# A change to a kernel

A Trainium2 kernel in raw Bass. Each change is traced through the code before it is run; then its result is given, and at the end why.

## The inputs

From the reference program:

~~~python
kernel_name = 'mk_hybrid_d1_jaxref_r8_c911b9'
~~~

The reference program's inputs, by name, type and shape:

~~~text
L0_attn_a_x: float32 [4, 512, 256]
L0_attn_a_norm_w: float32 [256]
L0_attn_a_in_proj_w: float32 [512, 256]
L0_attn_a_conv_w: float32 [4, 256, 256]
L0_attn_a_conv_b: float32 [256]
L0_attn_a_x_proj_w: float32 [96, 256]
L0_attn_a_dt_proj_w: float32 [256, 64]
L0_attn_a_dt_proj_b: float32 [256]
L0_attn_a_A_log: float32 [256, 16]
L0_attn_a_D: float32 [256]
L0_attn_a_out_proj_w: float32 [256, 256]
L0_attn_b_W_in: float32 [256, 1312]
L0_attn_b_A_log: float32 [64]
L0_attn_b_dt_bias: float32 [64]
L0_attn_b_B_norm_bias: float32 [1, 64]
L0_attn_b_C_norm_bias: float32 [1, 64]
L0_attn_b_W_out: float32 [512, 256]
L0_ffn_router_w: float32 [256, 8]
L0_ffn_router_b: float32 [8]
L0_ffn_expert_w: float32 [8, 256, 256]
L0_ffn_expert_b: float32 [8, 256]
L0_ffn_proj_w: float32 [256, 256]
L0_ffn_proj_b: float32 [256]
L0_ffn_norm_w: float32 [256]
~~~

## The kernel

This version passes the check below. Parts that the changes do not touch are left out, as marked.

~~~python
from contextlib import ExitStack
import concourse.bass as bass
import numpy as np
from concourse import mybir
F32 = mybir.dt.float32
BF16 = mybir.dt.bfloat16
F16 = mybir.dt.float16
ALU = mybir.AluOpType
ACT = mybir.ActivationFunctionType
AX = mybir.AxisListType.X
P = 128
NB = 4
T = 512
D = 256
KD = D // P
TB = T // P
NT = NB * TB
LN_EPS = 1e-5
class Chain:
    def __init__(self, eng, sem, per):
        self.eng, self.sem, self.per, self.base, self.k = eng, sem, per, 0, 0
# ... lines 22 to 37 left out
def phase_mamba(nc, x_res, ident, w, x_dram, load_later, bias, split):
    NS, R = 16, 64
# ... lines 40 to 42 left out
    with ExitStack() as ctx:
        def sb(name, shape, dt=F32):
            return ctx.enter_context(nc.sbuf_tensor("m_" + name, shape, dt))
        def ps(name, shape):
            return ctx.enter_context(nc.psum_tensor("m_" + name, shape, F32))
        def sem(name):
            return ctx.enter_context(nc.semaphore("m_" + name))
# ... lines 50 to 76 left out
        rest = sb("rest", [2 * 2 * NS, T])
# ... lines 78 to 93 left out
        front = [ps(f"front{j}", [P, T]) for j in range(2)]
        yps = ps("yps", [P, KD, T])
# ... lines 96 to 124 left out
        s_sz = sem("sz_ready")
# ... lines 126 to 141 left out
        s_g = sem("g_ready")
# ... lines 143 to 147 left out
        def is_first(b):
            return isinstance(b, int) and b == 0
# ... lines 150 to 152 left out
        def _(sp):
# ... lines 154 to 158 left out
            def rows(dst, src, sem):
# ... lines 160 to 177 left out
        def _(pool):
# ... lines 179 to 200 left out
            def residual(b, rows):
                pool.wait_ge(s_xn, b + 1)
                pool.wait_ge(s_h, b + 1)
                nc.gpsimd.tensor_tensor(rows, rows, xn[:], ALU.add).then_inc(s_res, 1)
# ... lines 205 to 223 left out
        def _(pe):
            def transposes(b):
                pe.wait_ge(s_h, b + 1)
                for k in range(KD):
                    if is_first(b):
                        pass
                    elif is_second(b):
                        pe.wait_ge(s_spin, b)
                        pe.wait_ge(s_sz, KD * b)
# ... lines 233 to 238 left out
            def in_proj(b, m, use, col, read, count):
                pe.wait_ge(s_hT, KD * (b + 1))
                pe.wait_ge(read, count)
# ... lines 242 to 267 left out
            def dt_proj(b):
                pe.wait_ge(s_dlow, b + 1)
                pe.wait_ge(s_sz, KD * b + 1)
# ... lines 271 to 305 left out
            def out_proj(b, fronts):
                pe.wait_ge(s_g, b + 1)
                pe.wait_ge(s_spin, fronts)
                pe.wait_ge(s_sz, KD * fronts)
# ... lines 310 to 356 left out
        def _(act):
# ... lines 358 to 364 left out
            def take_xc(b, k):
                act.wait_ge(s_full, full(b, XC + k))
                nc.scalar.activation(xc[:, k, CT - 1:], front[(XC + k) % 2][:], ACT.Copy).then_inc(s_xc, 1)
            def take_z(b, k):
                act.wait_ge(s_full, full(b, Z[k]))
                nc.scalar.activation(sz[:, b % 2, k, :], front[Z[k] % 2][:], ACT.Silu).then_inc(s_sz, 1)
# ... lines 371 to 376 left out
            def take_dlow(b):
                act.wait_ge(s_full, full(b, DBC))
                nc.scalar.activation(dlow[:], front[DBC % 2][0:R, :], ACT.Copy).then_inc(s_dlow, 1)
            def softplus(b):
                act.wait_ge(s_spin, b + 1)
                nc.scalar.activation(sp_e[:], sp_in[:], ACT.Exp).then_inc(s_spe, 1)
# ... lines 383 to 409 left out
            nc.scalar.activation(a_exp[:], a_log[:], ACT.Exp).then_inc(s_ae, 1)
# ... lines 411 to 416 left out
        def _(dve):
# ... lines 418 to 478 left out
            def gate(b):
# ... lines 480 to 485 left out
                dve.wait_ge(s_sz, KD * (b + 1))
                nc.vector.tensor_tensor(g, y2[:], sz[:, b % 2], ALU.mult).then_inc(s_g, 1)
            def add_output(b):
                dve.wait_ge(s_res, b + 1)
                for j in range(KD):
                    dve.wait_ge(s_o, KD * b + j + 1)
                    rows = x_res[:, bass.ds(TB * b + 2 * j, 2), :]
                    nc.vector.tensor_tensor(rows, rows, front[1 - j][:].rearrange("p (t d) -> p t d", t=2),
                                            ALU.add).then_inc(s_xo, 1)
# ... lines 495 to 543 left out
class FfnBiases:
    def __init__(self, nc, ctx, w):
# ... lines 546 to 550 left out
        self.loaded = ctx.enter_context(nc.semaphore("biases_loaded"))
# ... lines 552 to 585 left out
class FfnWeights:
    def __init__(self, nc, ctx, w, signals, kept, turn):
        E, EB = w["router_w"].shape[1], signals.EB
        self.w, self.signals, self.kept, self.turn = w, signals, kept, turn
        def sb(name, shape, dt=F32):
            return ctx.enter_context(nc.sbuf_tensor(f"f{turn}_{name}", shape, dt))
# ... lines 592 to 603 left out
class ExpertSplit:
    def __init__(self, nc, ctx, weights, scale, bias):
# ... lines 606 to 608 left out
        def sb(name, shape):
            return ctx.enter_context(nc.sbuf_tensor("split_" + name, shape, F32))
        def sem(name):
            return ctx.enter_context(nc.semaphore("split_" + name))
# ... lines 613 to 653 left out
        self.bank = bank
    def take_total(self, dve, bank):
        dve.wait_ge(self.s_sum, 1)
        self.nc.vector.tensor_reduce(self.total[:], bank[:, 0:self.NB_], AX, ALU.add).then_inc(self.s_step, 1)
# ... lines 658 to 686 left out
def phase_ffn(nc, x_res, ident, bias, weights, scale, load_now, tag):
# ... lines 688 to 694 left out
    with ExitStack() as ctx:
        def sb(name, shape, dt=F32):
            return ctx.enter_context(nc.sbuf_tensor(tag + name, shape, dt))
        def ps(name, shape):
            return ctx.enter_context(nc.psum_tensor(tag + name, shape, F32))
# ... lines 700 to 703 left out
        before = sb("before", [P, E, E])
# ... lines 705 to 714 left out
        zT = sb("zT", [P, 2, KD, P])
# ... lines 716 to 746 left out
        s_zT = sem("zT_ready")
# ... lines 748 to 761 left out
        s_y = sem("y_ready")
# ... lines 763 to 765 left out
        def is_first(t):
            return isinstance(t, int) and t == 0
# ... lines 768 to 811 left out
        def _(pe):
            def turn_z(tile, q):
                pe.wait_ge(s_z, tile + 1)
                if not is_first(tile):
                    pe.wait_ge(s_zT, tile)
# ... lines 817 to 819 left out
            def router(tile, q):
                pe.wait_ge(s_zT, tile + 1)
# ... lines 822 to 845 left out
            def project(tile, q):
                pe.wait_ge(s_cT, tile + 1)
                if not is_first(tile):
                    pe.wait_ge(s_y, tile)
# ... lines 850 to 880 left out
        def _(act):
            def take_zT(tile, q):
                act.wait_ge(s_zt, tile + 1)
                nc.scalar.activation(zh[:, q], zps[:], ACT.Copy, scale=scale.Z_UP)
                nc.scalar.activation(zT[:, q], zps[:], ACT.Copy).then_inc(s_zT, 1)
# ... lines 886 to 889 left out
            def silu(tile, q, j):
# ... lines 891 to 893 left out
                nc.scalar.activation(s[:, q, EB * j:EB * (j + 1), :].rearrange("p e n -> p (e n)"),
                                     hps[:, j, :], ACT.Silu, scale=scale.back[:]).then_inc(s_s, 1)
            def take_cT(tile, q):
                act.wait_ge(s_ct, tile + 1)
                nc.scalar.activation(cT[:, q], cps[:], ACT.Copy).then_inc(s_cT, 1)
            def square(tile, q):
                act.wait_ge(s_y, tile + 1)
# ... lines 901 to 927 left out
        def _(dve):
# ... lines 929 to 970 left out
            def rest_of_z(tile, q):
                dve.wait_ge(s_zT, tile + 1)
# ... lines 973 to 992 left out
            def add_input(tile, q, t):
                dve.wait_ge(s_o, tile + 1)
                nc.vector.tensor_tensor(y[:, q, :], ops[:], z[:, t, :], ALU.add).then_inc(s_y, 1)
            def finish(tile, q):
# ... lines 997 to 1001 left out
                nc.vector.tensor_tensor(x_res[:, tile, :], x_res[:, tile, :], o[:, q, :], ALU.add)
            def group(g, last):
# ... lines 1004 to 1008 left out
                for t in range(TB):
                    tile, q = TB * g + t, t % 2
                    ahead = not (last and t == TB - 1)
# ... lines 1012 to 1014 left out
                    if t == TB - 2 and not last:
# ... lines 1016 to 1029 left out
                if last:
# ... lines 1031 to 1047 left out
class SsdWeights:
    def __init__(self, nc, ctx, w):
        self.w = w
        H, DI, NS = w["A_log"].shape[0], w["W_out"].shape[0], w["B_norm_bias"].shape[1]
        self.w_in = ctx.enter_context(nc.sbuf_tensor("s_w_in", [P, KD, w["W_in"].shape[1]], F32))
        self.w_out = ctx.enter_context(nc.sbuf_tensor("s_w_out", [P, DI // P, D], F32))
        self.row = ctx.enter_context(nc.sbuf_tensor("s_row", [P, 2 * H + 2 * NS], F32))
        self.H, self.NS = H, NS
        self.loaded = ctx.enter_context(nc.semaphore("s_weights_loaded"))
        self.n_loads = 5 + KD
    def load(self, sp):
        w, row, H, NS, loaded = self.w, self.row, self.H, self.NS, self.loaded
        for n, name in enumerate(("A_log", "dt_bias")):
            sp.dma_start(row[:, n * H:(n + 1) * H], w[name].partition_broadcast(P)).then_inc(loaded, 16)
        for n, name in enumerate(("B_norm_bias", "C_norm_bias")):
            sp.dma_start(row[:, 2 * H + n * NS:2 * H + (n + 1) * NS],
# ... lines 1064 to 1067 left out
def phase_ssd(nc, x_res, ident, weights):
    w, w_in, w_out, row = weights.w, weights.w_in, weights.w_out, weights.row
    H = w["A_log"].shape[0]
    DI = w["W_out"].shape[0]
    HP = DI // H
    NS = w["B_norm_bias"].shape[1]
    NR = NS // 2
    Q = 32
    NC = P // Q
    NQ = P // Q
    HG = H // NQ
    NG = DI // P
    ST = NG
    REST = 2 * NS + 2 * H + NR
    BC, DT, LAM, TH = 0, 2 * NS, 2 * NS + H, 2 * NS + 2 * H
# ... lines 1083 to 1085 left out
    with ExitStack() as ctx:
        def sb(name, shape, dt=F32):
            return ctx.enter_context(nc.sbuf_tensor("s_" + name, shape, dt))
        def ps(name, shape):
            return ctx.enter_context(nc.psum_tensor("s_" + name, shape, F32))
        def sem(name):
            return ctx.enter_context(nc.semaphore("s_" + name))
        a_exp = sb("a_exp", [P, H])
        a_neg = sb("a_neg", [P, H])
        nbias = row[:, 2 * H:]
# ... lines 1096 to 1102 left out
        tri_c = sb("tri_c", [P, NC, Q])
        after = sb("after", [P, NC, Q])
        shift = sb("shift", [P, P])
        carry = sb("carry", [P, P])
        rep = sb("rep", [H, DI])
        in_chunk = sb("in_chunk", [P, NC])
        mask_rs = sb("mask_rs", [P, Q])
        mask_st = sb("mask_st", [P, Q])
# ... lines 1111 to 1116 left out
        zT = sb("zT", [P, KD, T])
        rest = sb("rest", [P, TB, REST])
        v = sb("v", [P, TB, H])
        vm = sb("vm", [P, TB, H])
        le = sb("le", [P, TB, H])
        dt = sb("dt", [P, TB, H])
        dtm = sb("dtm", [P, TB])
        th = sb("th", [P, TB, NR])
        pp = sb("pp", [P, TB, H])
        qq = v
        dA = sb("dA", [P, TB, H])
        dA2 = sb("dA2", [P, 2, TB, H])
# ... lines 1129 to 1133 left out
        kk = sb("kk", [P, TB, NR])
        arg = sb("arg", [P, TB, NR])
        aarg = kk
        sn = sb("sn", [P, TB, NR])
        cs = th
        rt = zn[:].rearrange("p t (i r) -> p (t i r)", r=NR).rearrange("p (k t a r) -> p k t a r", k=4, t=TB, a=2)
        br = sb("br", [P, TB, 2, NS])
        cbd = sb("cbd", [P, TB])
        bT = sb("bT", [P, T])
        cT = sb("cT", [P, 2, T])
        cbm = sb("cbm", [P, 2, T])
        bm = sb("bm", [P, 2, TB, NC, NS])
        gw = sb("gw", [P, 2, TB, H])
        ww = sb("ww", [P, 2, TB, H])
        dl = sb("dl", [P, 2, TB, H])
        xg = sb("xg", [P, 2, TB, DI])
        szT = sb("szT", [P, 2, NG, T])
        ecs = sb("ecs", [P, 2, NG, T])
        mst = sb("mst", [P, 2, H, Q])
        xbd = sb("xbd", [P, 2, NC, HG, NQ, HP])
        xw = sb("xw", [P, 2, DI])
        xdl = sb("xdl", [P, 2, DI])
        e = sb("e", [P, ST, NG, P])
        st = sb("st", [P, NG, 2 * NC, NS])
        pT = sb("pT", [P, NC // 2, DI])
        y = sb("y", [P, NG, P])
        y2 = sb("y2", [P, NG, P])
        strict = y2[:, 0, :].rearrange("p (c t) -> p c t", t=Q)
        gT = sb("gT", [P, NG, P])
# ... lines 1163 to 1173 stand in the diff
        s_ae = sem("a_exp_ready")
        s_var = sem("var_ready")
        s_pool = sem("pool_step")
        s_rstd = sem("rstd_ready")
        s_v = sem("vector_front_step")
        s_zn = sem("zn_ready")
        s_f = sem("front_full")
        s_zT = sem("zT_ready")
        s_rest = sem("rest_ready")
# ... lines 1183 to 1190 left out
        s_g = sem("g_ready")
# ... lines 1192 to 1195 left out
        s_xg = sem("xg_ready")
        s_hcs = sem("head_decay_ready")
        s_sz = sem("sz_ready")
        s_ecs = sem("ecs_ready")
# ... lines 1200 to 1202 left out
        s_prep = sem("x_scaled")
# ... lines 1204 to 1208 left out
        s_rs = sem("state_step")
# ... lines 1210 to 1213 left out
        s_t1 = sem("t1_ready")
        s_y = sem("y_ready")
# ... lines 1216 to 1222 left out
        ZT, RE, XP, CUM, QS, WC, BCT, CBT, HC, EC = 0, 2, 6, 11, 12, 13, 17, 18, 19, 20
        ZP = (10, 14, 15, 16)
        NF = 24
        was_read = ([(s_zT, KD, k + 1) for k in range(KD)] + [(s_rest, TB, t + 1) for t in range(TB)] +
                    [(s_xg, TB, t + 1) for t in range(TB)] + [(s_sz, NG, 1), (s_arg, 1, 1), (s_g, 1, 1), (s_dcs, 1, 1)] +
                    [(s_sz, NG, g + 1) for g in range(1, NG)] + [(s_bT, 4, 4), (s_cbm, 1, 1), (s_hcs, 1, 1)] +
                    [(s_ecs, NG, g + 1) for g in range(NG)])
        assert len(was_read) == NF
        block = ctx.enter_context(nc.Block())
        def is_first(n):
# ... lines 1233 to 1240 stand in the diff
        def _(pool):
            done = [0]
            def step(ins):
                done[0] += 1
                ins.then_inc(s_const, 1)
# ... lines 1246 to 1250 left out
            def scales(b):
                chain.begin(b)
                pool.wait_ge(s_var, b + 1)
                chain.link(nc.gpsimd.tensor_tensor(ve[:], mv[:, :, 1], eps[:], ALU.add))
                nc.gpsimd.tensor_tensor(rstd[:], ve[:], half[:, 0:TB], ALU.pow).then_inc(s_rstd, 1)
            def bc_scales(b):
                pool.wait_ge(s_bss, b + 1)
                chain.link(nc.gpsimd.tensor_tensor(bms[:], bss[:], per_ns[:], ALU.mult))
                chain.link(nc.gpsimd.tensor_tensor(bms[:], bms[:], rms_eps[:], ALU.add))
                nc.gpsimd.tensor_tensor(brr[:], bms[:], half[:], ALU.pow).then_inc(s_brr, 1)
            def spread_b(b):
                pool.wait_ge(s_br, b + 1)
                for t in range(TB):
                    ins = nc.gpsimd.tensor_tensor(bm[:, b % 2, t], bc_mid(br[:, t, 0, :], NC),
                                                  bc_last(in_chunk[:], NS), ALU.mult)
                ins.then_inc(s_bm, 1)
            def decay_operand(b, t):
                tile = TB * b + t
                pool.wait_ge(s_qq, b + 1)
                if not (isinstance(tile, int) and tile < 2):
                    pool.wait_ge(s_d, ST * tile - ST)
                nc.gpsimd.tensor_tensor(mst[:, t % 2], bc_last(dA2[:, b % 2, t, :], Q), bc_mid(mask_rs[:], H),
# ... lines 1273 to 1302 left out
            select(tri_c[:], ALU.is_ge, 0, [[Q, NC], [1, Q]], -1)
            select(tri_c[:], ALU.is_ge, 0, [[-Q, NC], [0, Q]], 1)
            select(after[:], ALU.is_gt, 0, [[-Q, NC], [-1, Q]], 1)
            select(after[:], ALU.is_gt, Q, [[Q, NC], [0, Q]], -1)
            select(shift[:], ALU.not_equal, 1, [[1, P]], -1, 1.0)
            select(carry[:], ALU.not_equal, 1 - P, [[1, P]], P, 1.0)
            select(in_chunk[:], ALU.is_ge, 0, [[-Q, NC]], 1)
            select(in_chunk[:], ALU.is_ge, Q - 1, [[Q, NC]], -1)
# ... lines 1311 to 1318 left out
            sequence(0, True)
            with pool.Fori(1, NB - 1) as b:
                sequence(b, True)
            sequence(NB - 1, False)
# ... lines 1323 to 1335 stand in the diff
                for t in range(TB):
                    mm = nc.tensor.transpose(bank[:, t * P:(t + 1) * P], zn[:, t, k * P:(k + 1) * P], ident[:])
                mm.then_inc(s_f, 1)
            def token_proj(b, t, use, cols):
                bank = claim(b, use)
                for k in range(KD):
                    mm = nc.tensor.matmul(bank[:, 0:cols.stop - cols.start], zT[:, k, t * P:(t + 1) * P],
                                          w_in[:, k, cols], start=(k == 0), stop=(k == KD - 1))
                mm.then_inc(s_f, 1)
            def project_rest(b, t):
                if t == 0:
                    pe.wait_ge(s_zT, KD * (b + 1))
                token_proj(b, t, RE + t, slice(2 * DI, 2 * DI + REST))
            def project_x(b, t):
                token_proj(b, t, XP + t, slice(DI, 2 * DI))
            def project_z(b, g):
                bank = claim(b, ZP[g])
                for k in range(KD):
                    mm = nc.tensor.matmul(bank[:], w_in[:, k, g * P:(g + 1) * P], zT[:, k, :],
                                          start=(k == 0), stop=(k == KD - 1))
                mm.then_inc(s_f, 1)
            def sum_angles(b):
                pe.wait_ge(s_qq, b + 1)
                cum = claim(b, CUM)[:, 0:TB * NR].rearrange("p (t n) -> p t n", t=TB)
                nc.tensor.matmul(cum, tri[:], th[:], start=True, stop=False, skip_group_check=True)
                for j in range(TB - 1):
                    mm = nc.tensor.matmul(cum[:, j + 1:, :], ones[:], bc_mid(th[:, j, :], TB - 1 - j),
                                          start=False, stop=(j == TB - 2), skip_group_check=True)
                mm.then_inc(s_f, 1)
            def next_token(b):
                nxt = claim(b, QS)[:, 0:TB * H].rearrange("p (t h) -> p t h", t=TB)
# ... lines 1367 to 1369 left out
            def following_decay(b):
                nc.tensor.matmul(claim(b, WC)[:, 0:TB * H], after[:].rearrange("p c t -> p (c t)"),
                                 dA[:].rearrange("p t h -> p (t h)"), start=True, stop=True).then_inc(s_f, 1)
            def turn_bc(b):
                pe.wait_ge(s_br, b + 1)
                bank = claim(b, BCT)
                for t in range(TB):
                    mm = nc.tensor.transpose(bank[:, t * P:(t + 1) * P], br[:, t].rearrange("p a n -> p (a n)"),
                                             ident[:])
                mm.then_inc(s_f, 1)
            def c_dot_b(b):
                pe.wait_ge(s_bT, 4 * (b + 1))
                bank = claim(b, CBT)
                for t in range(TB):
                    mm = nc.tensor.matmul(bank[:, t * P:(t + 1) * P], bT[:, t * P:(t + 1) * P],
# ... lines 1385 to 1387 left out
            def running_decay(b):
                bank = claim(b, HC)
                for t in range(TB):
                    mm = nc.tensor.matmul(bank[0:H, t * P:(t + 1) * P], dA[:, t, :],
# ... lines 1392 to 1394 left out
            def spread_decay(b, g):
                if g == 0:
                    pe.wait_ge(s_hcs, b + 1)
                nc.tensor.matmul(claim(b, EC + g)[:], rep[:, g * P:(g + 1) * P], bT[0:H, :], start=True,
# ... lines 1399 to 1410 left out
            def decays(tile, t, j):
# ... lines 1412 to 1414 left out
                if not (isinstance(step, int) and step < 2):
                    pe.wait_ge(s_e, step - 1)
                for i in range(NG):
                    hg = NG * j + i
                    mm = nc.tensor.matmul(dps[:, j % 2, i, :],
                                          mst[:, t % 2, hg * NQ:(hg + 1) * NQ, :].rearrange("p h s -> p (h s)"),
                                          tri_c[:].rearrange("p c t -> p (c t)"), start=(i == 0),
                                          stop=(i == NG - 1), skip_group_check=True)
# ... lines 1423 to 1438 stand in the diff
                mm.then_inc(s_Y, 1)
            def chunk_states(b, tile, t, pair):
                if pair == 0 and t == 0:
                    pe.wait_ge(s_bm, b + 1)
                if pair == 1 or not is_first(tile):
                    pe.wait_ge(s_rs, 2 * NC * (2 * tile + pair))
                for i in range(2):
                    g = 2 * pair + i
                    mm = nc.tensor.matmul(sps[:, i].rearrange("p c n -> p (c n)"), xw[:, t % 2, g * P:(g + 1) * P],
                                          bm[:, b % 2, t].rearrange("p c n -> p (c n)"), start=(i == 0),
                                          stop=(i == 1), skip_group_check=True)
# ... lines 1450 to 1462 stand in the diff
                    mm = nc.tensor.transpose(out[:, g * P:(g + 1) * P],
                                             st[:, g, slot:slot + 2, :].rearrange("p c n -> p (c n)"), ident[:])
                mm.then_inc(s_pt, 1)
            def earlier_chunks(b, tile, t):
                pe.wait_ge(s_pT, 2 * (tile + 1))
                for g in range(NG):
                    for pair in range(2):
                        at, n = t * P + pair * 2 * Q, 2 * Q
                        mm = nc.tensor.matmul(ops[:, g, pair * n:(pair + 1) * n], pT[:, pair, g * P:(g + 1) * P],
                                              cT[:, b % 2, at:at + n], start=(g == 0 and pair == 0),
                                              stop=(g == NG - 1 and pair == 1), skip_group_check=True)
                mm.then_inc(s_yo, 1)
            def tail(tile):
                pe.wait_ge(s_y2, tile + 1)
                for g in range(NG):
                    nc.tensor.matmul(mps[:, D:D + 1], y2[:, g, :], ones[:, 0:1], start=(g == 0), stop=(g == NG - 1))
                pe.wait_ge(s_gT, tile + 1)
                for g in range(NG):
                    mm = nc.tensor.matmul(mps[:, 0:D], gT[:, g, :], w_out[:, g, :], start=(g == 0),
                                          stop=(g == NG - 1))
                mm.then_inc(s_tail, 1)
            def sequence(b, ahead):
                for t in range(TB):
                    tile = TB * b + t
                    started = not (is_first(b) and t == 0)
                    for j in range(ST):
                        piece = [pieces.get((ST * t + j, i)) if ahead else None for i in range(2)]
                        if j + 1 < ST:
                            decays(tile, t, j + 1)
# ... lines 1492 to 1498 stand in the diff
                        if j == 1:
                            chunk_states(b, tile, t, 1)
                        if j >= 2:
# ... lines 1502 to 1511 stand in the diff
                        if piece[1]:
                            piece[1](b + 1)
                if not ahead:
                    earlier_tokens(tile, t, ST - 1)
# ... lines 1516 to 1525 left out
                sequence(b, True)
            sequence(NB - 1, False)
        @block.scalar
        def _(act):
# ... lines 1530 to 1541 stand in the diff
                nc.scalar.activation(vm[:], vm[:], ACT.Ln, bias=1.0).then_inc(s_vl, 1)
            def tanh(b):
                chain.begin(b)
                act.wait_ge(s_rest, TB * (b + 1))
# ... lines 1546 to 1552 stand in the diff
                chain.link(nc.scalar.activation(aarg[:], arg[:], ACT.Abs))
# ... lines 1554 to 1567 stand in the diff
                    nc.scalar.activation(cT[half_, b % 2, :].rearrange("p (c i t) -> p c i t", i=2, t=Q)[:, :, i],
                                         bank[NS:2 * NS, :].rearrange("p (c i t) -> p c i t", i=2, t=Q)[:, :, i],
# ... lines 1570 to 1579 stand in the diff
                      (5, 0): lambda b: (tanh(b), take_x(b, 0)), (5, 1): lambda b: take_x(b, 1),
                      (6, 0): exps, (6, 1): lambda b: take_x(b, 2), (7, 0): lambda b: take_x(b, 3),
                      (7, 1): lambda b: take_z(b, 0), (9, 0): chunk_decay,
                      (9, 1): lambda b: (trig(b), take_z(b, 1)),
                      (10, 0): lambda b: take_z(b, 2), (10, 1): lambda b: take_z(b, 3),
# ... lines 1585 to 1587 left out
            def decay(tile, j):
# ... lines 1589 to 1592 left out
                nc.scalar.activation(e[:, j].rearrange("p g t -> p (g t)"),
                                     dps[:, j % 2].rearrange("p g t -> p (g t)"), ACT.Exp).then_inc(s_e, 1)
            def take_prev(tile, pair):
                act.wait_ge(s_pt, 2 * tile + pair + 1)
                if pair == 0 and not is_first(tile):
                    act.wait_ge(s_yo, tile)
                src = (mps, ops[:].rearrange("p g t -> p (g t)"))[pair]
                nc.scalar.activation(pT[:, pair, :], src[:], ACT.Copy).then_inc(s_pT, 1)
            def square(tile):
                act.wait_ge(s_y, tile + 1)
# ... lines 1603 to 1622 left out
            nc.scalar.activation(a_exp[:], row[:, 0:H], ACT.Exp).then_inc(s_ae, 1)
# ... lines 1624 to 1632 left out
        def _(dve):
# ... lines 1634 to 1649 left out
            def raw(b):
                dve.wait_ge(s_rest, TB * (b + 1))
                chain.link(nc.vector.tensor_tensor(v[:], rest[:, :, DT:DT + H], bc_mid(row[:, H:2 * H], TB), ALU.add))
                nc.vector.tensor_scalar(vm[:], v[:], 30.0, None, ALU.min).then_inc(s_vm, 1)
                bc = rest[:, :, 0:2 * NS]
                chain.link(nc.vector.tensor_tensor(bsq[:].rearrange("p (t a) n -> p t (a n)", t=TB), bc, bc, ALU.mult))
                nc.vector.tensor_reduce(bss[:], bsq[:], AX, ALU.add).then_inc(s_bss, 1)
            def rates(b):
                dve.wait_ge(s_vl, b + 1)
                nc.vector.tensor_tensor(dt[:], v[:], vm[:], ALU.max)
                chain.link(nc.vector.tensor_scalar(le[:], le[:], 0.5, 0.5, ALU.mult, ALU.add))
                chain.link(nc.vector.tensor_scalar(dt[:], dt[:], 1e-4, 0.5, ALU.max, ALU.min))
                nc.vector.tensor_tensor(dA[:], dt[:], bc_mid(a_neg[:], TB), ALU.mult)
                nc.vector.tensor_reduce(dtm[:], dt[:], AX, ALU.add)
                chain.link(nc.vector.tensor_tensor(pp[:], dt[:], le[:], ALU.mult))
                nc.vector.tensor_scalar(dtm[:], dtm[:], -1.0 / H, None, ALU.mult)
                chain.link(nc.vector.tensor_copy(dA2[:, b % 2], dA[:]))
                nc.vector.tensor_tensor(th[:], rest[:, :, TH:TH + NR], bc_last(dtm[:], NR), ALU.mult)
                nc.vector.tensor_tensor(qq[:], dt[:], pp[:], ALU.subtract).then_inc(s_qq, 1)
                dve.wait_ge(s_brr, b + 1)
                chain.link(nc.vector.tensor_tensor(
                    bn, rest[:, :, 0:2 * NS].rearrange("p t (a n) -> p t a n", a=2),
                    brr[:].rearrange("p (t a) -> p t a", t=TB).unsqueeze(3).to_broadcast([P, TB, 2, NS]), ALU.mult))
                chain.link(nc.vector.tensor_tensor(
                    bn.rearrange("p t a n -> p t (a n)"), bn.rearrange("p t a n -> p t (a n)"),
# ... lines 1675 to 1681 stand in the diff
                chain.link(nc.vector.scalar_tensor_tensor(arg[:], kk[:], -TWO_PI_LO, arg[:], ALU.mult, ALU.add))
                nc.vector.tensor_scalar(arg[:], arg[:], 3.1415925, -3.1415925, ALU.min, ALU.max).then_inc(s_arg, 1)
# ... lines 1684 to 1690 stand in the diff
                cosb = cs[:].unsqueeze(2).to_broadcast([P, TB, 2, NR])
                sinb = sn[:].unsqueeze(2).to_broadcast([P, TB, 2, NR])
                nc.vector.tensor_tensor(rt[:, 0], x1, cosb, ALU.mult)
                nc.vector.tensor_tensor(rt[:, 1], x2, sinb, ALU.mult)
                nc.vector.tensor_tensor(rt[:, 2], x1, sinb, ALU.mult)
                chain.link(nc.vector.tensor_tensor(rt[:, 3], x2, cosb, ALU.mult))
                nc.vector.tensor_tensor(br[:, :, :, 0:NR], rt[:, 0], rt[:, 1], ALU.subtract)
                nc.vector.tensor_tensor(br[:, :, :, NR:], rt[:, 2], rt[:, 3], ALU.add).then_inc(s_br, 1)
                dve.wait_ge(s_br, b + 1)
                dve.wait_ge(s_dcs, b + 1)
                nc.vector.tensor_tensor(ww[:, b % 2], ww[:, b % 2], gw[:, b % 2], ALU.mult)
                chain.link(nc.vector.tensor_tensor(bsq[:, 0:TB, :], br[:, :, 0, :], br[:, :, 1, :], ALU.mult))
                chain.link(nc.vector.tensor_reduce(cbd[:], bsq[:, 0:TB, :], AX, ALU.add))
                nc.vector.tensor_tensor(dl[:, b % 2], pp[:], bc_last(cbd[:], H), ALU.mult).then_inc(s_front, 1)
            def mask_cb(b):
                dve.wait_ge(s_f, full(b, CBT))
                for c in range(NC):
                    rows = slice(c * Q, (c + 1) * Q)
# ... lines 1709 to 1715 stand in the diff
            def prepare(b, tile, t):
                if t == 0:
                    dve.wait_ge(s_front, b + 1)
                    dve.wait_ge(s_xg, TB * (b + 1))
                if not (isinstance(tile, int) and tile < 2):
                    dve.wait_ge(s_Y, ST * tile - ST)
                x = xg[:, b % 2, t, :].rearrange("p (h q) -> p h q", q=HP)
                for c in range(NC):
                    for i in range(NQ):
                        src = slice(c * Q, (c + 1) * Q)
                        nc.vector.tensor_tensor(
                            xbd[i * Q:(i + 1) * Q, t % 2, c, :, i, :],
                            x[src].rearrange("p (g i) q -> p i g q", i=NQ)[:, i],
                            heads(gw[src, b % 2, t, :].rearrange("p (g i) -> p i g", i=NQ)[:, i]), ALU.mult)
                nc.vector.tensor_tensor(xw[:, t % 2, :].rearrange("p (h q) -> p h q", q=HP), x,
                                        heads(ww[:, b % 2, t, :]), ALU.mult)
                nc.vector.tensor_tensor(xdl[:, t % 2, :].rearrange("p (h q) -> p h q", q=HP), x,
                                        heads(dl[:, b % 2, t, :]), ALU.mult).then_inc(s_prep, 1)
            def mask(b, tile, t, j):
# ... lines 1735 to 1737 left out
                nc.vector.tensor_tensor(e[:, j], e[:, j], bc_mid(cbm[:, b % 2, t * P:(t + 1) * P], NG),
                                        ALU.mult).then_inc(s_em, 1)
            def carry_states(b, tile, t, pair):
                if t == 0 and pair == 0:
# ... lines 1742 to 1745 left out
                    dve.wait_ge(s_ecs, NG * (b + 1))
                elif pair == 0:
                    dve.wait_ge(s_pt, 2 * tile)
                dve.wait_ge(s_S, 2 * tile + pair + 1)
                base = 4 * NC * tile + 2 * NC * pair
                for c in range(NC):
                    for i in range(2):
                        g, n = 2 * pair + i, 2 * c + i
                        if c > 0:
                            dve.wait_ge(s_rs, base + n - 1)
                        slot = NC * (t % 2) + c
                        at = t * P + c * Q + Q - 1
                        nc.vector.scalar_tensor_tensor(st[:, g, (slot + 1) % (2 * NC), :], st[:, g, slot, :],
                                                       ecs[:, b % 2, g, at:at + 1], sps[:, i, c, :], ALU.mult,
                                                       ALU.add).then_inc(s_rs, 1)
            def combine(b, tile, t):
                dve.wait_ge(s_yo, tile + 1)
                nc.vector.tensor_tensor(y[:], ops[:], ecs[:, b % 2, :, t * P:(t + 1) * P],
                                        ALU.mult).then_inc(s_t1, 1)
                dve.wait_ge(s_t1, tile + 1)
# ... lines 1766 to 1772 stand in the diff
            def mean_square(tile):
                dve.wait_ge(s_tail, tile + 1)
                nc.vector.tensor_scalar(ms[:], mps[:, D:D + 1], 1.0 / DI, RMS_EPS, ALU.mult, ALU.add).then_inc(s_ms, 1)
            def update(tile):
                dve.wait_ge(s_rr, tile + 1)
                nc.vector.scalar_tensor_tensor(x_res[:, tile, :], mps[:, 0:D], rr[:], x_res[:, tile, :], ALU.mult,
                                               ALU.add).then_inc(s_x, 1)
# ... lines 1780 to 1812 left out
            nc.vector.tensor_tensor(strict.rearrange("p c t -> p (c t)"), tri_c[:].rearrange("p c t -> p (c t)"),
                                    ident[:], ALU.subtract).then_inc(s_mask, 1)
            dve.wait_ge(s_mask, 1)
            nc.vector.tensor_reduce(mask_st[:], strict.rearrange("p c t -> p t c"), AX, ALU.add).then_inc(s_mask, 1)
            nc.vector.tensor_reduce(mask_rs[:], after[:].rearrange("p c t -> p t c"), AX, ALU.add).then_inc(s_mask, 1)
# ... lines 1818 to 1829 left out
def hybrid_block(nc, ins, kept, out):
    with ExitStack() as ctx:
        x_res = ctx.enter_context(nc.sbuf_tensor("x_res", [P, NT, D], F32))
        ident = ctx.enter_context(nc.sbuf_tensor("ident", [P, P], F32))
# ... lines 1834 to 1839 left out
        with ExitStack() as before_ffn2:
            ssd = SsdWeights(nc, before_ffn2, s)
            with ExitStack() as before_ssd:
# ... lines 1843 to 1846 left out
                with ExitStack() as first:
                    split = ExpertSplit(nc, first, ffn1, scale, bias)
                    phase_mamba(nc, x_res, ident, a, a["x"], load_later, bias, split)
                phase_ffn(nc, x_res, ident, bias, ffn1, scale, False, "f1_")
            phase_ssd(nc, x_res, ident, ssd)
        ffn2 = FfnWeights(nc, ctx, f, signals, kept, 2)
        phase_ffn(nc, x_res, ident, bias, ffn2, scale, True, "f2_")
# ... lines 1854 to 1860 left out
def kernel(**inputs):
# ... lines 1862 to 1867 left out
    for name, value in inputs.items():
        a = np.asarray(value)
        a = np.ascontiguousarray(a.T if name in _TURNED else a)
        arrays["in_" + name] = a
        aps[name] = nc.dram_tensor("in_" + name, a.shape, mb.dt.from_np(a.dtype), kind="ExternalInput").ap()
    out = nc.dram_tensor("out_x", (NB, T, D), F32, kind="ExternalOutput").ap()
# ... lines 1874 to 1878 left out
~~~

## The check

Each version is built for the chip and then run in the instruction-level simulator with its race detector on. The run must end, and the outputs must be finite and agree with the reference within bounds. A version can fail by a data race, a semaphore race, a deadlock, NaN or inf, wrong values, a read of memory that it has not written, or a refusal by the build. The simulator fills memory that was never written with NaN and refuses most reads of bytes that still belong to an earlier tile.

## Change 1, to the kernel above

~~~diff
--- before.py
+++ after.py
@@ -1163,11 +1163,11 @@
         ms = sb("ms", [P, 1])
         rr = sb("rr", [P, 1])
         dps = ps("dps", [P, 2, NG, P])
-        yps = ps("yps", [P, 2, NG, P])
+        yps = ps("yps", [P, NG, P])
         ops = ps("ops", [P, NG, P])
         sps = ps("sps", [P, 2, NC, NS])
         mps = ps("mps", [P, T])
-        fps = ps("fps", [P, T])
+        fps = [ps(f"fps{i}", [P, T]) for i in range(2)]
         s_half = sem("half_ready")
         s_const = sem("constants_ready")
         s_mask = sem("masks_ready")
@@ -1233,8 +1233,8 @@
             return isinstance(n, int) and n == 0
         def full(b, use):
             return b * NF + use + 1
-        def front(b, use):
-            return mps if is_first(b) and use % 2 else fps
+        def front(use):
+            return fps[use % 2]
         def heads(ap, n=HP):
             return bc_last(ap, n)
         @block.gpsimd
@@ -1323,13 +1323,12 @@
         @block.tensor
         def _(pe):
             def claim(b, use):
-                last = use - 2 if is_first(b) else use - 1
-                if last >= 0:
-                    read, per, count = was_read[last]
+                if use >= 2:
+                    read, per, count = was_read[use - 2]
                     pe.wait_ge(read, per * b + count)
                 elif not is_first(b):
                     pe.wait_ge(s_ecs, NG * b)
-                return front(b, use)
+                return front(use)
             def turn_zn(b, k):
                 pe.wait_ge(s_zn, b + 1)
                 bank = claim(b, ZT + k)
@@ -1423,16 +1422,16 @@
                 mm.then_inc(s_d, 1)
             def own_token(tile, t):
                 pe.wait_ge(s_prep, tile + 1)
-                if not (isinstance(tile, int) and tile < 2):
-                    pe.wait_ge(s_y, tile - 1)
+                if not is_first(tile):
+                    pe.wait_ge(s_y, tile)
                 for g in range(NG):
-                    nc.tensor.matmul(yps[:, t % 2, g, :], xdl[:, t % 2, g * P:(g + 1) * P], ident[:],
+                    nc.tensor.matmul(yps[:, g, :], xdl[:, t % 2, g * P:(g + 1) * P], ident[:],
                                      start=(g == 0), stop=False, skip_group_check=True)
             def earlier_tokens(tile, t, j):
                 pe.wait_ge(s_em, ST * tile + j + 1)
                 for i in range(NG):
                     for c in range(NC):
-                        mm = nc.tensor.matmul(yps[i * Q:(i + 1) * Q, t % 2, j, c * Q:(c + 1) * Q],
+                        mm = nc.tensor.matmul(yps[i * Q:(i + 1) * Q, j, c * Q:(c + 1) * Q],
                                               xbd[:, t % 2, c, NG * j + i].rearrange("p h q -> p (h q)"),
                                               e[:, j, i, c * Q:(c + 1) * Q], start=False,
                                               stop=(j == ST - 1 and c == NC - 1), skip_group_check=True)
@@ -1450,13 +1449,13 @@
                 mm.then_inc(s_S, 1)
             def turn_prev(tile, t, pair):
                 if pair == 0:
-                    pe.wait_ge(s_rs, 4 * NC * (tile + 1))
-                    if is_first(tile):
-                        pe.wait_ge(s_ecs, NG)
+                    pe.wait_ge(s_rs, 4 * NC * tile + 2 * NC + 2)
                     if not (isinstance(tile, int) and tile < 2):
                         pe.wait_ge(s_x, tile - 1)
-                elif not is_first(tile):
-                    pe.wait_ge(s_t1, tile)
+                else:
+                    pe.wait_ge(s_rs, 4 * NC * (tile + 1))
+                    if not is_first(tile):
+                        pe.wait_ge(s_t1, tile)
                 out = (mps, ops[:].rearrange("p g t -> p (g t)"))[pair]
                 slot = NC * (t % 2) + 2 * pair
                 for g in range(NG):
@@ -1492,7 +1491,6 @@
                         elif t + 1 < TB or ahead:
                             decays(tile + 1, (t + 1) % TB, 0)
                         if j == 0:
-                            own_token(tile, t)
                             chunk_states(b, tile, t, 0)
                             if started:
                                 earlier_chunks(b if t else b - 1, tile - 1, (t - 1) % TB)
@@ -1502,10 +1500,14 @@
                             turn_prev(tile, t, j - 2)
                         if piece[0]:
                             piece[0](b + 1)
-                        if j > 0:
-                            earlier_tokens(tile, t, j - 1)
-                        elif started:
+                        if j == 0 and started:
                             earlier_tokens(tile - 1, (t - 1) % TB, ST - 1)
+                        if j == 2:
+                            own_token(tile, t)
+                            earlier_tokens(tile, t, 0)
+                            earlier_tokens(tile, t, 1)
+                        if j == 3:
+                            earlier_tokens(tile, t, 2)
                         if j == 3 and started:
                             pe.wait_ge(s_pT, 2 * tile + 1)
                             tail(tile - 1)
@@ -1530,12 +1532,12 @@
             chain = Chain(act, s_act, 2)
             def take_zT(b, k):
                 act.wait_ge(s_f, full(b, ZT + k))
-                nc.scalar.activation(zT[:, k, :], front(b, ZT + k)[:], ACT.Copy).then_inc(s_zT, 1)
+                nc.scalar.activation(zT[:, k, :], front(ZT + k)[:], ACT.Copy).then_inc(s_zT, 1)
             def take_rest(b, t):
                 act.wait_ge(s_f, full(b, RE + t))
                 if t == 0 and not is_first(b):
                     act.wait_ge(s_trig, b)
-                nc.scalar.activation(rest[:, t, :], front(b, RE + t)[:, 0:REST], ACT.Copy).then_inc(s_rest, 1)
+                nc.scalar.activation(rest[:, t, :], front(RE + t)[:, 0:REST], ACT.Copy).then_inc(s_rest, 1)
             def exps(b):
                 act.wait_ge(s_vm, b + 1)
                 chain.link(nc.scalar.activation(vm[:], vm[:], ACT.Exp))
@@ -1546,7 +1548,7 @@
                 nc.scalar.activation(le[:], rest[:, :, LAM:LAM + H], ACT.Tanh, scale=0.5)
             def take_x(b, t):
                 act.wait_ge(s_f, full(b, XP + t))
-                nc.scalar.activation(xg[:, b % 2, t, :], front(b, XP + t)[:], ACT.Silu).then_inc(s_xg, 1)
+                nc.scalar.activation(xg[:, b % 2, t, :], front(XP + t)[:], ACT.Silu).then_inc(s_xg, 1)
             def trig(b):
                 act.wait_ge(s_arg, b + 1)
                 nc.scalar.activation(sn[:], arg[:], ACT.Sin)
@@ -1554,14 +1556,14 @@
                 nc.scalar.activation(cs[:], aarg[:], ACT.Sin, bias=half_pi[:], scale=-1.0).then_inc(s_trig, 1)
             def chunk_decay(b):
                 act.wait_ge(s_f, full(b, WC))
-                nc.scalar.activation(ww[:, b % 2].rearrange("p t h -> p (t h)"), front(b, WC)[:, 0:TB * H],
+                nc.scalar.activation(ww[:, b % 2].rearrange("p t h -> p (t h)"), front(WC)[:, 0:TB * H],
                                      ACT.Exp).then_inc(s_dcs, 1)
             def take_z(b, g):
                 act.wait_ge(s_f, full(b, ZP[g]))
-                nc.scalar.activation(szT[:, b % 2, g, :], front(b, ZP[g])[:], ACT.Silu).then_inc(s_sz, 1)
+                nc.scalar.activation(szT[:, b % 2, g, :], front(ZP[g])[:], ACT.Silu).then_inc(s_sz, 1)
             def take_bc(b):
                 act.wait_ge(s_f, full(b, BCT))
-                bank = front(b, BCT)
+                bank = front(BCT)
                 for i in range(2):
                     half_ = slice(i * NS, (i + 1) * NS)
                     nc.scalar.activation(bT[half_, :], bank[0:NS, :], ACT.Copy).then_inc(s_bT, 1)
@@ -1570,10 +1572,10 @@
                                          ACT.Copy).then_inc(s_bT, 1)
             def take_head_decay(b):
                 act.wait_ge(s_f, full(b, HC))
-                nc.scalar.activation(bT[0:H, :], front(b, HC)[0:H, :], ACT.Exp).then_inc(s_hcs, 1)
+                nc.scalar.activation(bT[0:H, :], front(HC)[0:H, :], ACT.Exp).then_inc(s_hcs, 1)
             def take_decay(b, g):
                 act.wait_ge(s_f, full(b, EC + g))
-                nc.scalar.activation(ecs[:, b % 2, g, :], front(b, EC + g)[:], ACT.Copy).then_inc(s_ecs, 1)
+                nc.scalar.activation(ecs[:, b % 2, g, :], front(EC + g)[:], ACT.Copy).then_inc(s_ecs, 1)
             pieces = {(2, 0): lambda b: take_zT(b, 0), (2, 1): lambda b: take_zT(b, 1),
                       (3, 0): lambda b: take_rest(b, 0), (3, 1): lambda b: take_rest(b, 1),
                       (4, 0): lambda b: take_rest(b, 2), (4, 1): lambda b: take_rest(b, 3),
@@ -1675,7 +1677,7 @@
                     bc_mid(nbias, TB), ALU.mult))
             def angles(b):
                 dve.wait_ge(s_f, full(b, CUM))
-                cum = front(b, CUM)[:, 0:TB * NR].rearrange("p (t n) -> p t n", t=TB)
+                cum = front(CUM)[:, 0:TB * NR].rearrange("p (t n) -> p t n", t=TB)
                 chain.link(nc.vector.tensor_scalar(kk[:], cum, float(1 / (2 * np.pi)), ROUND, ALU.mult, ALU.add))
                 chain.link(nc.vector.tensor_scalar(kk[:], kk[:], ROUND, None, ALU.subtract))
                 chain.link(nc.vector.scalar_tensor_tensor(arg[:], kk[:], -TWO_PI_HI, cum, ALU.mult, ALU.add))
@@ -1684,7 +1686,7 @@
             def seen_later(b):
                 dve.wait_ge(s_f, full(b, QS))
                 nc.vector.tensor_tensor(gw[:, b % 2], pp[:],
-                                        front(b, QS)[:, 0:TB * H].rearrange("p (t h) -> p t h", t=TB), ALU.add).then_inc(s_g, 1)
+                                        front(QS)[:, 0:TB * H].rearrange("p (t h) -> p t h", t=TB), ALU.add).then_inc(s_g, 1)
             def rotate(b):
                 dve.wait_ge(s_trig, b + 1)
                 x1, x2 = bn[:, :, :, 0:NR], bn[:, :, :, NR:]
@@ -1709,7 +1711,7 @@
                     for i in range(NQ):
                         ins = nc.vector.tensor_tensor(
                             cbm[i * Q:(i + 1) * Q, b % 2, :].rearrange("p (k t) -> p k t", t=P)[:, :, rows],
-                            front(b, CBT)[rows, :].rearrange("p (k t) -> p k t", t=P)[:, :, rows],
+                            front(CBT)[rows, :].rearrange("p (k t) -> p k t", t=P)[:, :, rows],
                             bc_mid(mask_st[rows], TB), ALU.mult)
                 ins.then_inc(s_cbm, 1)
                 chain.end()
@@ -1766,7 +1768,7 @@
                 dve.wait_ge(s_Y, ST * (tile + 1))
                 if not is_first(tile):
                     dve.wait_ge(s_tail, tile)
-                nc.vector.tensor_tensor(y[:], yps[:, t % 2], y[:], ALU.add).then_inc(s_y, 1)
+                nc.vector.tensor_tensor(y[:], yps[:], y[:], ALU.add).then_inc(s_y, 1)
                 dve.wait_ge(s_y, tile + 1)
                 dve.wait_ge(s_sz, NG * (b + 1))
                 nc.vector.tensor_tensor(gT[:], y[:], szT[:, b % 2, :, t * P:(t + 1) * P], ALU.mult).then_inc(s_gT, 1)
~~~

### Trace

Step 1. The hunks in order:
- PSUM declarations: `yps` goes from `[P, 2, NG, P]` to `[P, NG, P]`. `fps` becomes a list of two `[P, T]` tensors.
- `front` drops `b` and returns `fps[use % 2]`. `mps` no longer serves as a front bank.
- `claim` waits on `was_read[use - 2]` for every block. Uses 0 and 1 of later blocks wait on `s_ecs`.
- `own_token` waits `s_y >= tile`, and `earlier_tokens` loses the `t % 2` index.
- `turn_prev` pair 0 waits `s_rs >= 4*NC*tile + 2*NC + 2`. Pair 1 takes the full `s_rs` count. The `s_ecs` wait goes.
- The tensor `sequence` moves `own_token` from j=0 to j=2 and regroups the `earlier_tokens` calls.
- The scalar and vector readers call `front(use)`, and `combine` reads `yps[:]`.

Step 2. Does PSUM still fit? T = 512 and P = 128. `NG` is 4, because `NG = DI // P` and `DI`, the first size of `W_out`, is 512. `turn_bc` transposes `br` rows of 2*NS values and `take_bc` reads `bank[NS:2 * NS, :]`, so 2*NS is at most 128 and NS at most 64.
- `dps` takes 2*4*128*4 = 4096 B, two banks.
- `yps` takes 2048 B, one bank.
- `ops` takes one bank, `sps` at most 2*4*64*4 = 2048 B is one, and `mps` is one.
- `fps` takes two banks.

The total is eight banks of 2 KiB, exactly the 16 KiB per partition that the Trainium skill gives in its PSUM page. The old sum was also eight. The names `s_fps0` and `s_fps1` are distinct.

Step 3. Does `claim` guard the right bank? Use u sits in bank u % 2, and its previous holder is u-2. The list, index by index: 0-1 `s_zT`, 2-5 `s_rest`, 6-9 `s_xg`, 10 `s_sz` 1, 11 `s_arg`, 12 `s_g`, 13 `s_dcs`, 14-16 `s_sz` 2-4, 17 `s_bT` 4, 18 `s_cbm`, 19 `s_hcs`, 20-23 `s_ecs`. These match ZT, RE, XP, ZP[0], CUM, QS, WC, ZP[1..3], BCT, CBT, HC, EC.

Trips:
- b=0, use 2 waits `s_zT >= 1`.
- b=1, use 12 waits `s_sz >= 5`, the read of use 10.
- b=3, use 23 waits `s_ecs >= 14`, the read of EC+1 (use 21).
- b=1, uses 0 and 1 wait `s_ecs >= 4`, which covers uses 22 and 23 of block 0.

CUM is read by two vector instructions. The later one is a `chain.link` before the instruction that raises `s_arg`, so that count follows both reads. Each bank's reader is closed before reuse.

Step 4. Did the stronger use-1 wait in later blocks protect some SBUF buffer as well?
- `zT`: `take_zT` waits for block b's own ZT in `s_f`. Matmuls complete in program order, so `project_z` of b-1 is past.
- `bT[0:H]`: `take_head_decay` waits `full(b, HC)`, after `c_dot_b`. `spread_decay` waits `s_hcs`.
- `th`, which is also `cs`: `trig` waits `s_arg`, after the CUM matmuls that read `th`.
- `dA`: `rates(b+1)` waits `s_vl`, which stands behind the next block's `rest` and so behind `running_decay(b)`.
- `rest`: `take_rest` at t=0 keeps `s_trig`.

The reads of `dA` and `qq` in QS and WC follow `sum_angles`, whose `pe.wait_ge(s_qq, b + 1)` stands earlier on the queue in use order. Block 0 already used the distance of two, so these producers were needed there too. No lost edge appears.

Step 5. Is every front reader moved to the same name? ZT, RE, XP, WC, ZP, BCT, HC and EC on scalar and CUM, QS and CBT on vector all use `front(use)`. Left-out lines might mention `front(b, ...)`, but no use number lacks a printed reader.

Step 6. Does one `yps` suffice? For tile 5, `earlier_tokens(4, 0, 3)` is issued at j=0 of tile 5. `own_token(5)` comes at j=2 and waits `s_y >= 5`. `s_y` rises once per `combine`, on `tensor_tensor(y[:], yps[:], y[:], ALU.add)`, so five means the read for tile 4 is complete. That read itself waited `s_Y >= 20`, all four pieces of tile 4. Then `start=(g == 0)` clears the bank's written-bits, g=1..3 overwrite, and `start=False` pieces accumulate. Tile 0 needs no wait. Tile 15 has its last piece at `if not ahead: earlier_tokens(tile, t, ST - 1)`. Pieces per tile are 0 and 1 at j=2, 2 at j=3, and 3 at the next j=0 or the end: four, in ascending `s_Y` order. Shapes agree with `y`.

Step 7. Can the later `own_token` starve an operand buffer? `xdl` and `xbd` are double by `t % 2`, and `prepare` waits `s_Y >= 4*tile - 4`, so tile-2 is consumed. `e[:, j]` is read later for j=0, now at j=2, while the next `decays(tile + 1, 0)` is issued at j=3. The scalar wait before overwriting `e` is left out, but its count of `s_Y` would keep its meaning because the piece order is unchanged.

Step 8. Is the smaller `s_rs` count right? Pair 0 reads `st[:, g, slot:slot + 2]` for all four g. Each tile adds 16: eight for pair 0, then eight for pair 1, with n = 2c+i. For t > 0 slot+0 comes from the previous tile; at t = 0 it is slot 0, which `carry_states` clears before its first carry. Slot+1 is written at c=0: g 0,1 at counts 1,2 and g 2,3 at counts 9,10. The wait is 16*tile + 10, precisely count 10. Tile 0 waits 10, tile 7 waits 122, tile 15 waits 250. The remaining carries write slot+2 onward, so bytes do not overlap. For odd tiles c=3 writes slot (7+1) % 8 = 0, while pair 0 reads 4 and 5.

Pair 1 reads slot+2 and slot+3 under the full count. Reuse by the next tile has `dve.wait_ge(s_pt, 2 * tile)` for t>0; the t=0 form is partly left out and unchanged.

Step 9. Is dropping `s_ecs` at tile 0 safe for `mps`? No front use lives there now. `carry_states` at t=0 also waits `s_ecs` before any `s_rs`. Later tiles wait `s_x >= tile - 1`, after `update(tile-2)`, and `tail(tile-1)` waits `s_pT >= 2*tile + 1` before overwriting. `ops` keeps `s_t1 >= tile`.

Step 10. Can `own_token` deadlock on `s_y >= tile`? `combine(tile-1)` needs `s_yo` and `s_Y`, both issued on tensor at j=0 of the tile, and `s_tail >= tile - 1`, from j=3 of the previous tile. None lies after `own_token(tile)`. The vector queue's order is left out. Already `turn_prev` pair 1 at j=3 needs `s_t1 >= tile` from the same `combine`, so the vector queue cannot put it behind `earlier_tokens(tile, t, 2)` or `tail(tile-1)`. The new exposure is narrow: a vector wait before `combine(tile-1)` on `earlier_tokens(tile, t, 0)` or `earlier_tokens(tile, t, 1)`, on `decays(tile+1, 0)` or on the j=2 `piece[1]`. Masks 0 to 2 of the current tile do not need those, because `decays(tile, t, 2)` is issued at the head of j=1. No printed line forms a cycle.

Step 11. Weighing: no fault is found. The riskiest new access is the single-bank `own_token` write into `yps`, closed by `pe.wait_ge(s_y, tile)`. The early `st` read is closed by the exact count of ten. The remaining risk is a deadlock through the unseen vector order. The forecast is a pass.

Verdict before the run: it passes the check (chance of passing: 80 in 100).

### Result

The version failed with a data race.

~~~text
RaceCondition: Single-core race (core 0)
READ(s_xw) without proper synchronization with prior op WRITE(s_xw) which is DVE instruction #871, but this READ is only synchronized with DVE instructions through #854.
Prior Instruction I-7821 : DVE TensorTensor out=[dt.float32@s_xw_set:[[1024, 128], [1, 512]]] in=[dt.float32@s_xg_set:[[4096, 128], [1, 512]], dt.float32@s_ww_set:[[512, 128], [1, 64], [0, 8]]] op=AluOpType.mult 
Current Instruction I-5070 :  PE Matmult wait:S[s_bm_ready]>=1 out=[dt.float32@s_sps_set:[[512, 128], [1, 256]]] in=[dt.float32@s_bm_set:[[2048, 128], [1, 256]], dt.float32@s_xw_set:[[1024, 128], [1, 128]]] start_tensor_calc=True stop_tensor_calc=False tile_size=(128, 128) tile_position=(0, 0) 
~~~

## Trying a fix

The message says that a PE matmul reads `s_xw` while the DVE multiply that writes it is instruction #871 and PE is synchronized with DVE only through #854. The output `s_sps` and the wait on `s_bm_ready` mark the matmul as `chunk_states` pair 0 at t = 0. Its `xw[:, t % 2]` comes from `prepare`, whose last instruction raises `s_prep` once per tile. The only printed PE wait on that count is `pe.wait_ge(s_prep, tile + 1)` in `own_token`. Before the change `own_token` stood directly ahead of `chunk_states` at j == 0. The hunk that moves it to j == 2 put the wait behind both pairs at j = 0 and j = 1. Step 7 checked only the reuse of the operand buffers. The repair must order PE after `prepare(tile)` before the first read of `xw`. A wait in pair 0 covers pair 1 by queue order and keeps `own_token` at j == 2.

~~~diff
--- before.py
+++ after.py
@@ -1438,4 +1438,6 @@
                 mm.then_inc(s_Y, 1)
             def chunk_states(b, tile, t, pair):
+                if pair == 0:
+                    pe.wait_ge(s_prep, tile + 1)
                 if pair == 0 and t == 0:
                     pe.wait_ge(s_bm, b + 1)
~~~

Pair 0 now waits for `prepare(tile)`, whose `s_prep` increment follows the `xw` write, and pair 1 comes later on the same queue. The threshold and place equal those of the passing kernel, so this wait should bring no new deadlock. `own_token` and `earlier_tokens` read `xdl` and `xbd` later still. What remains is a fault that the first one hid: the `s_y` wait at j == 2 against the unseen vector order, or the early `st` read. Both look sound, so a pass is likely. Chance of passing: 86 in 100.

The patched version passed the check.

The run confirms that the missing wait on `s_prep` was the fault and that no further one hid behind it in the simulator; the patched version was not run on a chip. The patch cures it and gives up no part of the change. The wait stands where the passing kernel had it. The one left in `own_token` is now redundant and could go. The pass also answers the forecast's doubt over the unseen vector order for this check.

## Why change 1 failed

A semaphore wait orders whatever follows it on its queue, so it protects more than the call that contains it. In the passing kernel the wait inside `own_token` also covered the `xw` reads of the `chunk_states` calls behind it.

A chip would be exposed too: the Trainium skill's architecture page says engines run in parallel and synchronize only through semaphores, so the matmul could read `xw` before it is written.

The trace in hindsight. Step 7 went wrong. It asked only whether the later `own_token` could "starve an operand buffer", looked at `xdl`, `xbd` and `e`, and for the first two rested on `prepare` waiting `s_Y >= 4*tile - 4`. That protects against overwriting too soon, not against a first read too soon. It treated the waits inside the moved call as if they served only that call.

The trace does not mention `xw`. The printed code shows the gap: `chunk_states` reads `xw[:, t % 2, g * P:(g + 1) * P]`, its own waits are on `s_bm` and `s_rs`, and for tile 0, pair 0 there is no `s_rs` wait at all.

Step 11's "no fault is found" falls with it. The bank, `s_y` and `s_rs` counts of steps 2, 3, 6 and 8 hold on recount, and the patched version keeps those lines.

To carry over. When a call that contains a semaphore wait is moved later on its queue, list the instructions it used to precede and check that other waits still cover the producer of each operand they read and the earlier users of each buffer they overwrite; here the reported read of `xw` was guarded only by the wait inside `own_token`.
